# A change to a kernel

A Trainium2 kernel in Tile. Each change is traced through the code before it is run; then its result is given, and at the end why.

## The inputs

From the reference program:

~~~python
kernel_name = 'mk_xattn_ffn_d2_seqx_r8_22d154'
~~~

The reference program's inputs, by name, type and shape:

~~~text
x: float32 [32, 56, 256]
ctx_2048: float32 [32, 1500, 256]
mask_BxS2_bk0: bool [32, 1500]
L0_xattn_decay: float32 []
L0_xattn_W_in: float32 [256, 256]
L0_xattn_b_in: float32 [256]
L0_xattn_W_out: float32 [256, 256]
L0_xattn_b_out: float32 [256]
L0_xattn_gamma: float32 [256]
L0_xattn_beta: float32 [256]
L0_ffn_gate_w: float32 [16, 256]
L0_ffn_w_gate: float32 [16, 176, 256]
L0_ffn_w_up: float32 [16, 176, 256]
L0_ffn_w_down: float32 [16, 256, 176]
L1_ffn_gate_w: float32 [2, 256]
L1_ffn_w_gate: float32 [2, 1024, 256]
L1_ffn_w_up: float32 [2, 1024, 256]
L1_ffn_w_down: float32 [2, 256, 1024]
~~~

## The kernel

This version passes the check below. Lines that stand in the diff are not repeated here, as marked.

~~~python
from contextlib import ExitStack
import concourse.bass as bass
import concourse.tile as tile
from concourse import mybir
from concourse.masks import make_identity
# ... lines 6 to 11 stand in the diff
PSUM = bass.MemoryType.PSUM
DRAM = bass.MemoryType.DRAM
P = 128
B, S, D, T = 32, 56, 256, 1500
KD = D // P
NP = B // 2
GP = 4
NG = NP // GP
TOK = 2 * S
GT = GP * TOK
TA = 11
TM = P * TA
# ... lines 24 to 32 stand in the diff
@with_exitstack
def xattn_ffn_kernel(
    ctx: ExitStack,
    tc: tile.TileContext,
    x: bass.AP,
    cx: bass.AP,
    mask: bass.AP,
    decay: bass.AP,
    w_in: bass.AP,
    b_in: bass.AP,
    w_out: bass.AP,
    b_out: bass.AP,
    gamma: bass.AP,
    beta: bass.AP,
    gw0: bass.AP,
    wg0: bass.AP,
    wu0: bass.AP,
    wd0: bass.AP,
    gw1: bass.AP,
    wg1: bass.AP,
    wu1: bass.AP,
    wd1: bass.AP,
    out: bass.AP,
):
    nc = tc.nc
    V, A, PE, G = nc.vector, nc.scalar, nc.tensor, nc.gpsimd
# ... lines 59 to 64 stand in the diff
    make_identity(nc, ident)
    flip = const.tile([P, P], F32, name="flip")
    G.memset(flip, 0.0)
    G.affine_select(
        out=flip, in_=flip, compare_op=ALU.not_equal, fill=1.0,
        base=-(P - 1), pattern=[[1, P]], channel_multiplier=1,
    )
    ones = const.tile([P, P], F32, name="ones")
# ... lines 73 to 83 stand in the diff
            out=c[:, 0:TA, :], in_=cx[b, 0:TM, :].rearrange("(p j) d -> p j d", j=TA)
        )
        nc.sync.dma_start(out=c[0:TR, TA, :], in_=cx[b, TM:T, :])
        return c
    def chunk(j):
        return P if j < TA else TR
    def norm_scales(src, n):
        st = small.tile([P, GP, 6], F32, tag="st", name="st")
        mv = small.tile([P, GP, 2], F32, tag="mv", name="mv")
        rs = small.tile([P, GP], F32, tag="rs", name="rs")
        for q in range(n):
            V.bn_stats(out=st[:, q, :], in_=src[:, q, :])
            V.bn_aggr(out=mv[:, q, :], in_=st[:, q, :])
        A.activation(rs[:, :n], mv[:, :n, 1], AF.Sqrt, bias=eps)
        V.reciprocal(rs[:, :n], rs[:, :n])
        return mv, rs
    def norm(dst, src, n):
        mv, rs = norm_scales(src, n)
        for q in range(n):
            V.tensor_scalar(
# ... lines 104 to 113 stand in the diff
            kd = p1.tile([1, 4], F32, name="kd")
            nc.sync.dma_start(out=kd[:, 0:1], in_=decay)
            V.scalar_tensor_tensor(
                kd[:, 1:2], kd[:, 0:1], -1.0, kd[:, 0:1], ALU.mult, ALU.min
            )
            A.activation(kd[:, 1:2], kd[:, 1:2], AF.Exp)
            V.tensor_scalar(kd[:, 2:3], kd[:, 1:2], 1.0, None, ALU.add)
            V.reciprocal(kd[:, 2:3], kd[:, 2:3])
            V.tensor_scalar(kd[:, 3:4], kd[:, 0:1], 0.0, kd[:, 1:2], ALU.is_ge, ALU.max)
            V.tensor_tensor(kd[:, 3:4], kd[:, 3:4], kd[:, 2:3], ALU.mult)
            crow = p1.tile([1, T], F32, name="crow")
            V.tensor_tensor_scan(
                crow, kd[:, 3:4].to_broadcast([1, T]), ones[0:1, 0:1].to_broadcast([1, T]), 0.0,
                ALU.mult, ALU.add,
            )
            ccol = p1.tile([P, NCH], F32, name="ccol")
            xv = x.rearrange("(p h) s d -> h s p d", h=2)
            for h in range(2):
                nc.scalar.dma_start(out=xr[64 * h : 64 * h + S, :, :], in_=xv[h])
            nc.scalar.dma_start(out=gw0_sb, in_=gw0)
            nc.scalar.dma_start(out=gw1_sb, in_=gw1)
            win_sb = p1.tile([P, KD, D], F32, name="win_sb")
            wout_sb = p1.tile([P, KD, D], F32, name="wout_sb")
            bin_sb = p1.tile([P, KD], F32, name="bin_sb")
            bout_sb = p1.tile([1, D], F32, name="bout_sb")
            gam = p1.tile([P, D], F32, name="gam")
            bet = p1.tile([P, D], F32, name="bet")
            nc.scalar.dma_start(out=win_sb, in_=w_in)
            nc.scalar.dma_start(out=wout_sb, in_=w_out)
            nc.scalar.dma_start(out=bin_sb, in_=b_in)
            nc.scalar.dma_start(out=bout_sb, in_=b_out)
            nc.scalar.dma_start(out=gam, in_=gamma.partition_broadcast(P))
            nc.scalar.dma_start(out=bet, in_=beta.partition_broadcast(P))
            cz = p1.tile([P, NCH, 2 * B - 1], F32, name="cz")
            G.memset(cz, 0.0)
            cr = ps.tile([P, 512], F32, tag="ps", name="cr")
            crv = crow[:, TR:T].rearrange("o (p j) -> o j p", j=TA)
            for j in range(TA):
                PE.matmul(
                    cr[:, j : j + 1], lhsT=crv[:, j, :], rhs=ones[0:1, 0:1], start=True, stop=True
                )
            PE.matmul(
                cr[0:TR, TA : TA + 1], lhsT=crow[:, 0:TR], rhs=ones[0:1, 0:1],
                start=True, stop=True,
            )
            V.tensor_copy(ccol[:, 0:TA], cr[:, 0:TA])
            V.tensor_copy(ccol[0:TR, TA : TA + 1], cr[0:TR, TA : TA + 1])
            cf = ps.tile([P, 512], F32, tag="ps", name="cf")
            PE.matmul(cf[:, 0:TA], lhsT=flip, rhs=ccol[:, 0:TA], start=True, stop=True)
            for j in range(TA):
                V.tensor_copy(cz[:, j, B - 1 : B], cf[:, TA - 1 - j : TA - j])
            cg = ps.tile([P, 512], F32, tag="ps", name="cg")
            PE.matmul(
                cg[0:TR, 0:1], lhsT=flip[0:TR, P - TR : P], rhs=ccol[0:TR, TA : TA + 1],
                start=True, stop=True,
            )
# ... lines 170 to 181 stand in the diff
                        r = chunk(j)
                        PE.matmul(
                            acc[32 * g : 32 * g + 32, :],
                            lhsT=cz[0:r, j, B - 1 - b : 2 * B - 1 - b],
                            rhs=c[0:r, j, :],
# ... lines 187 to 193 stand in the diff
                for p in range(GP * g, GP * g + GP):
# ... lines 195 to 203 stand in the diff
            PE.matmul(cp[:, 0:1], lhsT=ones, rhs=cs, start=True, stop=True)
            call = p1.tile([P, 1], F32, name="call")
            V.tensor_copy(call, cp[:, 0:1])
            bcol = p1.tile([P, KD], F32, name="bcol")
            V.tensor_scalar(bcol, bin_sb, call, 1.0 / T, ALU.mult, ALU.mult)
            acc_sb = p1.tile([P, D], F32, name="acc_sb")
            V.tensor_copy(acc_sb, acc)
            sp = ps.tile([P, 512], F32, tag="ps", name="sp")
            for k in range(KD):
                PE.matmul(
                    sp[:, k * B : (k + 1) * B], lhsT=acc_sb[:, k * P : (k + 1) * P], rhs=sel4,
                    start=True, stop=True,
                )
            s_sb = p1.tile([P, KD, B], F32, name="s_sb")
            V.tensor_copy(s_sb.rearrange("p k b -> p (k b)"), sp[:, 0 : KD * B])
            hp = ps.tile([P, 512], F32, tag="ps", name="hp")
            h_sb = p1.tile([P, KD, B], F32, name="h_sb")
            for e in range(KD):
                for k in range(KD):
                    PE.matmul(
                        hp[:, e * B : (e + 1) * B],
                        lhsT=win_sb[:, k, e * P : (e + 1) * P], rhs=s_sb[:, k, :],
                        start=(k == 0), stop=(k == KD - 1),
                    )
            for e in range(KD):
                V.tensor_scalar(
                    h_sb[:, e, :], hp[:, e * B : (e + 1) * B], 1.0 / T, bcol[:, e : e + 1],
                    ALU.mult, ALU.add,
                )
            mp = ps.tile([P, 512], F32, tag="ps", name="mp")
            for k in range(KD):
                PE.matmul(
                    mp[0:B, 0:D], lhsT=h_sb[:, k, :], rhs=wout_sb[:, k, :],
                    start=(k == 0), stop=False,
                )
            PE.matmul(mp[0:B, 0:D], lhsT=ones[0:1, 0:B], rhs=bout_sb, start=False, stop=True)
            m_sb = p1.tile([B, D], F32, name="m_sb")
            V.tensor_copy(m_sb, mp[0:B, 0:D])
            for g in range(NG):
# ... lines 243 to 397 stand in the diff
                        )
                    p = GP * g + q
                    A.copy(
# ... lines 401 to 413 stand in the diff
    ) as ctp, tc.tile_pool(name="at2", bufs=2) as at2, tc.tile_pool(
        name="at_tr", bufs=2, space=PSUM
    ) as ptr, tc.tile_pool(name="at_sc", bufs=3, space=PSUM) as psc, tc.tile_pool(
        name="at_pt", bufs=2, space=PSUM
    ) as ppt, tc.tile_pool(name="at_o", bufs=1, space=PSUM) as po:
        def transposed(b):
            c = ctxs[b]
            cT = ctp.tile([P, KD, T], F32, tag="cT", name="cT")
            for k in range(KD):
                for n in range(3):
                    tp = ptr.tile([P, 512], F32, tag="tr", name="tp")
                    for jj in range(4):
                        r = chunk(4 * n + jj)
                        PE.transpose(
                            tp[:, jj * P : jj * P + r],
                            c[0:r, 4 * n + jj, k * P : (k + 1) * P],
                            ident[0:r, 0:r],
                        )
                    dst = cT[:, k, 512 * n : 512 * n + widths[n]]
                    if n == 1:
                        V.tensor_copy(dst, tp[:, 0 : widths[n]])
                    else:
                        A.copy(dst, tp[:, 0 : widths[n]])
            return cT
        def mask_terms(p):
            mu = at.tile([P, T], U8, tag="mu", name="mu")
            for h in range(2):
                nc.sync.dma_start(
                    out=mu[64 * h : 64 * h + 64, :], in_=mask[2 * p + h, :].partition_broadcast(64)
                )
            mf = at2.tile([P, T], F32, tag="mf", name="mf")
            G.tensor_scalar(
                mf[:, 0:TM].rearrange("q (j p) -> q j p", p=P),
                mu[:, 0:TM].rearrange("q (p j) -> q j p", j=TA),
                -1.0, BIG, ALU.add, ALU.mult,
            )
            G.tensor_scalar(mf[:, TM:T], mu[:, TM:T], -1.0, BIG, ALU.add, ALU.mult)
            return mf
        def scores(p, cTs, mf):
            sc = at2.tile([P, T], F32, tag="sc", name="sc")
            mx3 = small.tile([P, 4], F32, tag="mx3", name="mx3")
            for n in range(3):
                w = widths[n]
                cols = slice(512 * n, 512 * n + w)
                sp = psc.tile([P, 512], F32, tag="sp", name="sp")
                for k in range(KD):
                    for h in range(2):
                        PE.matmul(
                            sp[64 * h : 64 * h + 64, 0:w],
                            lhsT=xnp[:, k, p * P + 64 * h : p * P + 64 * h + 64],
                            rhs=cTs[h][:, k, cols],
                            start=(k == 0), stop=(k == KD - 1),
                        )
                V.tensor_tensor_reduce(
                    out=sc[:, cols], in0=sp[:, 0:w], in1=mf[:, cols], scale=1.0,
                    scalar=-3.0e38, op0=ALU.add, op1=ALU.max, accum_out=mx3[:, n : n + 1],
                )
            V.tensor_reduce(mx3[:, 3:4], mx3[:, 0:3], AX.X, ALU.max)
            return sc, mx3
        def attend(p, sc, mx3):
            nb = small.tile([P, 3], F32, tag="nb", name="nb")
            V.tensor_scalar(nb[:, 0:1], mx3[:, 3:4], -ISC, None, ALU.mult)
            A.activation(sc, sc, AF.Exp, bias=nb[:, 0:1], scale=ISC, accum_out=nb[:, 1:2])
            V.reciprocal(nb[:, 1:2], nb[:, 1:2])
            V.tensor_scalar(nb[:, 2:3], mx3[:, 3:4], -0.5 * BIG, None, ALU.is_gt)
            V.tensor_tensor(nb[:, 2:3], nb[:, 2:3], nb[:, 1:2], ALU.mult)
            pT = at.tile([P, NCH, P], F32, tag="pT", name="pT")
            for n in range(3):
                tp = ppt.tile([P, 512], F32, tag="pt", name="tp")
                for jj in range(4):
                    j = 4 * n + jj
                    r = chunk(j)
                    PE.transpose(
                        tp[0:r, jj * P : (jj + 1) * P], sc[:, j * P : j * P + r], ident
                    )
                full = 4 if n < 2 else 3
                V.tensor_copy(
                    pT[:, 4 * n : 4 * n + full, :].rearrange("p j c -> p (j c)"),
                    tp[:, 0 : full * P],
                )
                if full < 4:
                    V.tensor_copy(pT[0:TR, TA, :], tp[0:TR, 3 * P : 4 * P])
            op = po.tile([P, D], F32, tag="op", name="op")
            for j in range(NCH):
                r = chunk(j)
                for h in range(2):
                    PE.matmul(
                        op[64 * h : 64 * h + 64, :],
                        lhsT=pT[0:r, j, 64 * h : 64 * h + 64],
                        rhs=ctxs[2 * p + h][0:r, j, :],
                        start=(j == 0), stop=(j == NCH - 1),
                    )
            V.scalar_tensor_tensor(
                xr[:, p, :], op, nb[:, 2:3], xr[:, p, :], ALU.mult, ALU.add
            )
        mf = mask_terms(0)
        cTs = [transposed(0), transposed(1)]
        for p in range(NP):
            sc, mx3 = scores(p, cTs, mf)
            if p + 1 < NP:
                mf = mask_terms(p + 1)
                cTs = [transposed(2 * p + 2), transposed(2 * p + 3)]
            attend(p, sc, mx3)
            for h in range(2):
                del ctxs[2 * p + h]
# ... lines 519 to 562 stand in the diff
    import numpy as np
    import concourse.bacc as bacc
    from concourse.bass_utils import run_bass_kernel_spmd
    a = {k: np.asarray(v) for k, v in inputs.items()}
    def up(w, n):
        return _halves(w.reshape(n, D).T)
    def down(w, n):
        return w.transpose(0, 2, 1).reshape(n // P, P, D).transpose(1, 0, 2)
    feeds = [
        ("x", a["x"]),
        ("cx", a["ctx_2048"]),
        ("mask", a["mask_BxS2_bk0"]),
        ("decay", a["L0_xattn_decay"].reshape(1, 1)),
        ("w_in", _halves(a["L0_xattn_W_in"].T)),
        ("b_in", a["L0_xattn_b_in"].reshape(KD, P).T),
        ("w_out", _halves(a["L0_xattn_W_out"].T)),
        ("b_out", a["L0_xattn_b_out"].reshape(1, D)),
        ("gamma", a["L0_xattn_gamma"]),
        ("beta", a["L0_xattn_beta"]),
        ("gw0", _halves(a["L0_ffn_gate_w"].T)),
        ("wg0", up(a["L0_ffn_w_gate"], E0 * F0)),
        ("wu0", up(a["L0_ffn_w_up"], E0 * F0)),
        ("wd0", down(a["L0_ffn_w_down"], E0 * F0)),
        ("gw1", _halves(a["L1_ffn_gate_w"].T)),
        ("wg1", up(a["L1_ffn_w_gate"], E1 * F1)),
        ("wu1", up(a["L1_ffn_w_up"], E1 * F1)),
        ("wd1", down(a["L1_ffn_w_down"], E1 * F1)),
    ]
    nc = bacc.Bacc("TRN2", target_bir_lowering=False, num_devices=1)
    arrays, args = {}, []
    for name, v in feeds:
        v = np.ascontiguousarray(v)
        arrays[f"in_{name}"] = v
        args.append(
            nc.dram_tensor(
                f"in_{name}", v.shape, mybir.dt.from_np(v.dtype), kind="ExternalInput"
            ).ap()
        )
    args.append(nc.dram_tensor("out_0", (B, S, D), F32, kind="ExternalOutput").ap())
    with tile.TileContext(nc) as tc:
        xattn_ffn_kernel(tc, *args)
    r = run_bass_kernel_spmd(nc, [arrays], core_ids=[0])
    return r.results[0]["out_0"]
~~~

## The check

Each version is built for the chip and then run in the instruction-level simulator with its race detector on. The run must end, and the outputs must be finite and agree with the reference within bounds. A version can fail by a data race, a semaphore race, a deadlock, NaN or inf, wrong values, a read of memory that it has not written, or a refusal by the build. The simulator fills memory that was never written with NaN and refuses most reads of bytes that still belong to an earlier tile. Tile gives a tile its slot at its first write; tiles of one tag take their slots in the order in which the code first writes them, while other ready work may be reordered; a deadlock over slots is found when the kernel is built.

## Change 1, to the kernel above

~~~diff
--- before.py
+++ after.py
@@ -6,6 +6,7 @@
 from concourse._compat import with_exitstack
 F32 = mybir.dt.float32
 U8 = mybir.dt.uint8
+I32 = mybir.dt.int32
 AF = mybir.ActivationFunctionType
 ALU = mybir.AluOpType
 AX = mybir.AxisListType
@@ -24,9 +25,14 @@
 TR = T - TM
 NCH = TA + 1
 E0, F0, K0 = 16, 176, 6
-NF0 = E0 * F0 // P
-E1, F1 = 2, 1024
-NF1 = E1 * F1 // P
+E1, F1, K1 = 2, 1024, 1
+NQ1 = 4
+H0 = F0 // 2
+H1 = F1 // NQ1 // 2
+W0 = 2 * KD * F0 + 2 * D
+W1 = 2 * KD * (F1 // NQ1) + 2 * D
+NB0 = (B * S * K0 + E0 * (P - 1)) // P
+NB1 = (B * S * K1 + E1 * (P - 1)) // P
 EPS = 1e-5
 BIG = 1e30
 ISC = 1.0 / 16.0
@@ -59,6 +65,7 @@
     const = ctx.enter_context(tc.tile_pool(name="const", bufs=1))
     small = ctx.enter_context(tc.tile_pool(name="small", bufs=3))
     rows = ctx.enter_context(tc.tile_pool(name="rows", bufs=2))
+    allrows = ctx.enter_context(tc.tile_pool(name="allrows", bufs=1))
     cpool = ctx.enter_context(tc.tile_pool(name="ctx", bufs=4))
     dram = ctx.enter_context(tc.tile_pool(name="scratch", bufs=1, space=DRAM))
     ident = const.tile([P, P], F32, name="ident")
@@ -73,11 +80,23 @@
     G.memset(ones, 1.0)
     eps = const.tile([P, 1], F32, name="eps")
     G.memset(eps, EPS)
+    before = const.tile([P, P], F32, name="before")
+    G.memset(before, 1.0)
+    G.affine_select(
+        out=before, in_=before, compare_op=ALU.is_gt, fill=0.0,
+        base=0, pattern=[[1, P]], channel_multiplier=-1,
+    )
+    valid = const.tile([P, 1], F32, name="valid")
+    V.tensor_reduce(
+        valid, ident.rearrange("p (h s) -> p h s", s=64)[:, :, 0:S], AX.XY, ALU.add
+    )
+    row = const.tile([P, 1], F32, name="row")
+    V.tensor_reduce(row, before, AX.X, ALU.add)
+    V.tensor_scalar(row, row, -1.0, float(P - 1), ALU.mult, ALU.add)
     xr = const.tile([P, NP, D], F32, name="xr")
     G.memset(xr, 0.0)
     gw0_sb = const.tile([P, KD, E0], F32, name="gw0_sb")
     gw1_sb = const.tile([P, KD, E1], F32, name="gw1_sb")
-    xnp = const.tile([P, KD, NP * P], F32, name="xnp")
     def load_ctx(b):
         c = cpool.tile([P, NCH, D], F32, tag="ctx", name=f"ctx{b}")
         nc.sync.dma_start(
@@ -104,10 +123,203 @@
                 dst[:, q, :], src[:, q, :], mv[:, q, 0:1], rs[:, q : q + 1],
                 ALU.subtract, ALU.mult,
             )
+    def normed_rows(pool, tiles):
+        xn = pool.tile([P, len(tiles), D], F32, tag="all", name="xn")
+        for g in range(0, len(tiles), GP):
+            norm(xn[:, g : g + GP, :], xr[:, tiles[g] : tiles[g] + GP, :], GP)
+        return xn
+    def gate_probs(rt, ptr, pl, xn, n, gw, ne):
+        lp = pl.tile([P, 512], F32, tag="gu", name="lp")
+        for q in range(n):
+            tp = ptr.tile([P, 512], F32, tag="tr", name="tp")
+            for k in range(KD):
+                PE.transpose(tp[:, k * P : (k + 1) * P], xn[:, q, k * P : (k + 1) * P], ident)
+            xT = rows.tile([P, KD * P], F32, tag="xT", name="xT")
+            A.copy(xT, tp[:, 0 : KD * P])
+            for k in range(KD):
+                PE.matmul(
+                    lp[:, q * ne : (q + 1) * ne], lhsT=xT[:, k * P : (k + 1) * P],
+                    rhs=gw[:, k, :], start=(k == 0), stop=(k == KD - 1),
+                )
+        lv = lp[:, 0 : n * ne].rearrange("p (q e) -> p q e", e=ne)
+        mx = rt.tile([P, n], F32, name="mx")
+        V.tensor_reduce(mx, lv, AX.X, ALU.max)
+        pr = rt.tile([P, n, ne + 2], F32, name="pr")
+        V.memset(pr[:, :, ne : ne + 2], -1.0)
+        pv = pr[:, :, 0:ne]
+        V.tensor_tensor(pv, lv, mx.unsqueeze(2).to_broadcast([P, n, ne]), ALU.subtract)
+        A.activation(pv, pv, AF.Exp)
+        V.tensor_reduce(mx, pv, AX.X, ALU.add)
+        V.reciprocal(mx, mx)
+        V.tensor_tensor(pv, pv, mx.unsqueeze(2).to_broadcast([P, n, ne]), ALU.mult)
+        return pr
+    def places(rt, pl, sel, n, ne, kk, nb, wcols):
+        sf = sel.rearrange("p q e -> p (q e)")
+        rk = pl.tile([P, 512], F32, tag="gu", name="rk")
+        PE.matmul(rk[:, 0 : n * ne], lhsT=before, rhs=sf, start=True, stop=True)
+        tot = pl.tile([P, 512], F32, tag="gu", name="tot")
+        PE.matmul(tot[:, 0 : n * ne], lhsT=ones, rhs=sf, start=True, stop=True)
+        cnt = rt.tile([P, ne, n], F32, name="cnt")
+        V.tensor_copy(cnt, tot[:, 0 : n * ne].rearrange("p (q e) -> p e q", e=ne))
+        keep = rt.tile([P, ne, n], F32, name="keep")
+        G.memset(keep, 1.0)
+        G.memset(keep[:, :, 0:1], 0.0)
+        upto = rt.tile([P, ne, n], F32, name="upto")
+        V.tensor_tensor_scan(
+            upto.rearrange("p e q -> p (e q)"), keep.rearrange("p e q -> p (e q)"),
+            cnt.rearrange("p e q -> p (e q)"), 0.0, ALU.mult, ALU.add,
+        )
+        bi = rt.tile([P, ne], I32, name="bi")
+        V.tensor_scalar(bi, upto[:, :, n - 1], float(P - 1), None, ALU.add)
+        V.tensor_scalar(bi, bi, 7, None, ALU.logical_shift_right)
+        nbe = rt.tile([P, ne], F32, name="nbe")
+        V.tensor_copy(nbe, bi)
+        bend = rt.tile([P, ne], F32, name="bend")
+        V.tensor_tensor_scan(bend, ones[:, 0:ne], nbe, 0.0, ALU.mult, ALU.add)
+        first = rt.tile([P, ne], F32, name="first")
+        V.tensor_tensor(first, bend, nbe, ALU.subtract)
+        V.tensor_scalar(first, first, float(P), 1.0, ALU.mult, ALU.add)
+        V.tensor_tensor(upto, upto, cnt, ALU.subtract)
+        V.tensor_tensor(upto, upto, first.unsqueeze(2).to_broadcast([P, ne, n]), ALU.add)
+        pos = rt.tile([P, n, ne], F32, name="pos")
+        V.tensor_tensor(
+            pos, rk[:, 0 : n * ne].rearrange("p (q e) -> p q e", e=ne),
+            upto.rearrange("p e q -> p q e"), ALU.add,
+        )
+        V.tensor_tensor(pos, pos, sel, ALU.mult)
+        if kk > 1:
+            top = rt.tile([P, n, 8], F32, name="top")
+            for q in range(n):
+                V.max(out=top[:, q, :], in_=pos[:, q, :])
+            top = top[:, :, 0:kk]
+        else:
+            top = rt.tile([P, n, 1], F32, name="top")
+            V.tensor_reduce(top, pos, AX.X, ALU.add)
+        pad = rt.tile([P, 1], F32, name="pad")
+        V.tensor_scalar(pad, valid, -float(nb * P + 1), float(nb * P), ALU.mult, ALU.add)
+        to = rt.tile([P, n, kk], I32, name="to")
+        V.tensor_scalar(to, top, pad, None, ALU.add)
+        of = rt.tile([P, n, kk], I32, name="of")
+        V.tensor_scalar(of, top, -1.0, 0.0, ALU.add, ALU.max)
+        past = rt.tile([P, ne], F32, name="past")
+        V.tensor_scalar(past, bend, row, None, ALU.is_le)
+        ex = rt.tile([P, 1], F32, name="ex")
+        V.tensor_reduce(ex, past, AX.X, ALU.add)
+        V.tensor_scalar(ex, ex, float(ne - 1), float(wcols), ALU.min, ALU.mult)
+        ep = pl.tile([P, 512], F32, tag="gu", name="ep")
+        PE.transpose(ep[0:1, 0:P], ex, ident)
+        ei = rt.tile([1, P], I32, name="ei")
+        V.tensor_copy(ei, ep[0:1, 0:P])
+        return to, of, ei
+    def scatter_rows(name, xn, to, n, kk, nb):
+        xs = dram.tile([nb * P, D], F32, name=f"xs{name}")
+        for q in range(n):
+            for k in range(kk):
+                i = G.indirect_dma_start(
+                    out=xs, out_offset=bass.IndirectOffsetOnAxis(ap=to[:, q, k : k + 1], axis=0),
+                    in_=xn[:, q, :], in_offset=None,
+                    bounds_check=nb * P - 1, oob_is_err=False,
+                )
+                tc.declare_no_dep(i.ins, group=f"xs{name}", reason="no two rows have one place")
+                tc.add_to_no_dep_group(f"xs{name}", i.ins)
+        return xs
+    def expert_blocks(name, nb, xs, ei, w, nq, f, wk, ptr, pgu, pht, py):
+        fp = f // nq
+        h = fp // 2
+        doff = 2 * KD * fp
+        piece = doff + 2 * D
+        ys = dram.tile([nb * P, D], F32, name=f"ys{name}")
+        units = [(i, u) for i in range(nb) for u in range(nq)]
+        xT, at, hs, hT, y = {}, {}, {}, {}, {}
+        def rows_in(i):
+            xb = wk.tile([P, D], F32, tag="xb", name="xb")
+            nc.sync.dma_start(out=xb, in_=xs[i * P : (i + 1) * P, :])
+            tp = ptr.tile([P, 512], F32, tag="tr", name="tp")
+            for k in range(KD):
+                PE.transpose(tp[:, k * P : (k + 1) * P], xb[:, k * P : (k + 1) * P], ident)
+            xT[i] = wk.tile([P, KD * P], F32, tag="xbT", name="xbT")
+            A.copy(xT[i], tp[:, 0 : KD * P])
+        def gate_up(i, u):
+            if u == 0:
+                at[i] = PE.value_load(
+                    ei[0:1, i : i + 1], min_val=0, max_val=w.shape[1] - nq * piece
+                )
+            gu = pgu.tile([P, 512], F32, tag="gu", name="gu")
+            for k in range(KD):
+                PE.matmul(
+                    gu[:, 0 : 2 * fp], lhsT=xT[i][:, k * P : (k + 1) * P],
+                    rhs=w[:, bass.ds(at[i] + (u * piece + k * 2 * fp), 2 * fp)],
+                    start=(k == 0), stop=(k == KD - 1),
+                )
+            sg = wk.tile([P, fp], F32, tag="sg", name="sg")
+            A.activation(sg, gu[:, 0:fp], AF.Silu)
+            hs[i, u] = wk.tile([P, fp], F32, tag="hs", name="hs")
+            V.tensor_tensor(hs[i, u], sg, gu[:, fp : 2 * fp], ALU.mult)
+        def turn(i, u):
+            tp = pht.tile([P, 512], F32, tag="ht", name="tp")
+            a = hs.pop((i, u))
+            for c in range(2):
+                PE.transpose(tp[0:h, c * P : (c + 1) * P], a[:, c * h : (c + 1) * h], ident)
+            hT[i, u] = wk.tile([h, 2 * P], F32, tag="hT", name="hT")
+            V.tensor_copy(hT[i, u], tp[0:h, 0 : 2 * P])
+        def down(i, u):
+            if u == 0:
+                y[i] = py.tile([P, 512], F32, tag="y", name="y")
+            a = hT.pop((i, u))
+            for c in range(2):
+                PE.matmul(
+                    y[i][:, 0:D], lhsT=a[:, c * P : (c + 1) * P],
+                    rhs=w[0:h, bass.ds(at[i] + (u * piece + doff + c * D), D)],
+                    start=(u == 0 and c == 0), stop=(u == nq - 1 and c == 1),
+                )
+            if u == nq - 1:
+                yb = wk.tile([P, D], F32, tag="yb", name="yb")
+                A.copy(yb, y.pop(i)[:, 0:D])
+                nc.sync.dma_start(out=ys[i * P : (i + 1) * P, :], in_=yb)
+        with tc.manual_schedule(engines={mybir.EngineType.PE}):
+            rows_in(0)
+            for t in range(len(units) + 2):
+                if t < len(units):
+                    gate_up(*units[t])
+                if 0 <= t - 1 < len(units):
+                    turn(*units[t - 1])
+                if t < len(units) and units[t][1] == 0 and units[t][0] + 1 < nb:
+                    rows_in(units[t][0] + 1)
+                if t >= 2:
+                    down(*units[t - 2])
+        return ys
+    def gather_add(gp, tiles, ys, of, ws, kk):
+        for q, p in enumerate(tiles):
+            for k in range(kk):
+                yg = gp.tile([P, D], F32, tag="yg", name="yg")
+                G.indirect_dma_start(
+                    out=yg, out_offset=None, in_=ys,
+                    in_offset=bass.IndirectOffsetOnAxis(ap=of[:, q, k : k + 1], axis=0),
+                )
+                V.scalar_tensor_tensor(
+                    xr[:, p, :], yg, ws[:, q, k : k + 1], xr[:, p, :], ALU.mult, ALU.add
+                )
     with tc.tile_pool(name="w0", bufs=1) as w0p:
-        wg0_sb = w0p.tile([P, KD, E0 * F0], F32, name="wg0_sb")
-        wu0_sb = w0p.tile([P, KD, E0 * F0], F32, name="wu0_sb")
-        wd0_sb = w0p.tile([P, NF0, D], F32, name="wd0_sb")
+        w0_sb = w0p.tile([P, E0, W0], F32, name="w0_sb")
+        def load_up0(m, w):
+            for k in range(KD):
+                nc.sync.dma_start(
+                    out=w0_sb[:, :, (2 * k + m) * F0 : (2 * k + m + 1) * F0],
+                    in_=w[:, k, :].rearrange("p (e f) -> p e f", f=F0),
+                )
+        def load_down0(w):
+            for e in range(E0):
+                for c in range(2):
+                    r = 0
+                    while r < H0:
+                        f = e * F0 + c * H0 + r
+                        n = min(H0 - r, P - f % P)
+                        o = 2 * KD * F0 + c * D
+                        nc.sync.dma_start(
+                            out=w0_sb[r : r + n, e, o : o + D],
+                            in_=w[f % P : f % P + n, f // P, :],
+                        )
+                        r += n
         with tc.tile_pool(name="p1", bufs=1) as p1, tc.tile_pool(
             name="p1_ps", bufs=2, space=PSUM
         ) as ps, tc.tile_pool(name="p1_acc", bufs=1, space=PSUM) as psa:
@@ -170,12 +382,14 @@
             V.tensor_copy(cz[0:TR, TA, B - 1 : B], cg[0:TR, 0:1])
             acc = psa.tile([P, D], F32, name="acc")
             ncq = NCH // 4
-            w0_after = {12: (wg0_sb, wg0), 18: (wu0_sb, wu0), 24: (wd0_sb, wd0)}
+            w0_after = {
+                12: lambda: load_up0(0, wg0), 18: lambda: load_up0(1, wu0),
+                24: lambda: load_down0(wd0),
+            }
             for b in range(B):
                 c = load_ctx(b)
                 if b in w0_after:
-                    sb, w = w0_after[b]
-                    nc.sync.dma_start(out=sb, in_=w)
+                    w0_after[b]()
                 for m in range(ncq):
                     for g in range(4):
                         j = 4 * m + g
@@ -187,7 +401,7 @@
                             start=(b == 0 and m == 0),
                             stop=(b == B - 1 and m == ncq - 1),
                         )
-            xn0 = p1.tile([P, NP, D], F32, name="xn0")
+            xn0 = allrows.tile([P, NP, D], F32, tag="all", name="xn0")
             for g in range(NG):
                 gs = slice(GP * g, GP * g + GP)
                 norm(xn0[:, gs, :], xr[:, gs, :], GP)
@@ -195,9 +409,6 @@
                     G.tensor_tensor(xr[:, p, :], xr[:, p, :], bet, ALU.add)
             sel4 = p1.tile([P, B], F32, name="sel4")
             V.tensor_reduce(sel4, ident.rearrange("p (g b) -> p b g", b=B), AX.X, ALU.add)
-            selb = p1.tile([B, B, 64], F32, name="selb")
-            V.tensor_copy(selb, ident[0:B, 0:B].unsqueeze(2).to_broadcast([B, B, 64]))
-            selbf = selb.rearrange("q b s -> q (b s)")
             cs = p1.tile([P, 1], F32, name="cs")
             V.tensor_reduce(cs, cz[:, :, B - 1], AX.X, ALU.add)
             cp = ps.tile([P, 512], F32, tag="ps", name="cp")
@@ -243,155 +454,68 @@
                 gs = slice(GP * g, GP * g + GP)
                 for p in range(GP * g, GP * g + GP):
                     bp = ps.tile([P, 512], F32, tag="ps", name="bp")
-                    PE.matmul(
-                        bp[:, 0:D], lhsT=selbf[:, p * P : (p + 1) * P], rhs=m_sb,
-                        start=True, stop=True,
-                    )
+                    for h in range(2):
+                        PE.matmul(
+                            bp[64 * h : 64 * h + 64, 0:D],
+                            lhsT=ident[0:B, 2 * p + h : 2 * p + h + 1].to_broadcast([B, 64]),
+                            rhs=m_sb, start=True, stop=True,
+                        )
                     V.tensor_tensor(xn0[:, p, :], xn0[:, p, :], bp[:, 0:D], ALU.add)
                 norm(xn0[:, gs, :], xn0[:, gs, :], GP)
                 for p in range(GP * g, GP * g + GP):
                     G.tensor_tensor(xn0[:, p, :], xn0[:, p, :], gam, ALU.mult)
                     V.tensor_tensor(xr[:, p, :], xr[:, p, :], xn0[:, p, :], ALU.add)
         ctxs = {b: load_ctx(b) for b in range(4)}
-        def normed_rows(g):
-            xn = rows.tile([P, GP, D], F32, tag="xn", name="xn")
-            norm(xn, xr[:, GP * g : GP * g + GP, :], GP)
-            return xn
-        def experts(g, pools, nf, ne, xnT, wg, wu, wd, weight):
-            wk, pgu, py = pools
-            ys = [py.tile([P, GT], F32, tag=f"y{k}", name=f"y{k}") for k in range(KD)]
-            hs = {}
-            for i in range(nf + 1):
-                if i < nf:
-                    gp = pgu.tile([P, GT], F32, tag="gp", name="gp")
-                    up = pgu.tile([P, GT], F32, tag="up", name="up")
-                    for w, o in ((wg, gp), (wu, up)):
-                        for k in range(KD):
-                            PE.matmul(
-                                o, lhsT=w[:, k, i * P : (i + 1) * P], rhs=xnT[:, k, :],
-                                start=(k == 0), stop=(k == KD - 1),
-                            )
-                    sg = wk.tile([P, GT], F32, tag="sg", name="sg")
-                    A.activation(sg, gp, AF.Silu)
-                    V.tensor_tensor(sg, sg, up, ALU.mult)
-                    hh = wk.tile([P, GT], F32, tag="hh", name="hh")
-                    V.tensor_tensor(hh, sg, weight(i), ALU.mult)
-                    hs[i] = hh
-                if i > 0:
-                    hh = hs.pop(i - 1)
-                    for k in range(KD):
-                        PE.matmul(
-                            ys[k], lhsT=wd[:, i - 1, k * P : (k + 1) * P], rhs=hh,
-                            start=(i == 1), stop=(i == nf),
-                        )
-            return ys
-        def add_back(g, ys, yT, pm):
-            for k in range(KD):
-                A.copy(
-                    yT[:, k, :].rearrange("p (b s) -> p b s", s=64)[:, :, 0:S],
-                    ys[k].rearrange("p (b s) -> p b s", s=S),
-                )
-            for q in range(GP):
-                tp = pm.tile([P, 512], F32, tag="pm", name="tp")
-                for k in range(KD):
-                    PE.transpose(
-                        tp[:, k * P : (k + 1) * P], yT[:, k, q * P : (q + 1) * P], ident
-                    )
-                p = GP * g + q
-                V.tensor_tensor(xr[:, p, :], xr[:, p, :], tp[:, 0:D], ALU.add)
-        def group_T(wk, pm, xn):
-            xnT = wk.tile([P, KD, GT], F32, tag="xnT", name="xnT")
-            for q in range(GP):
-                tp = pm.tile([P, 512], F32, tag="pm", name="tp")
-                for k in range(KD):
-                    PE.transpose(
-                        tp[:, k * P : (k + 1) * P], xn[:, q, k * P : (k + 1) * P], ident
-                    )
-                for k in range(KD):
-                    V.tensor_copy(
-                        xnT[:, k, q * TOK : (q + 1) * TOK].rearrange("p (h s) -> p h s", s=S),
-                        tp[:, k * P : (k + 1) * P].rearrange("p (h s) -> p h s", s=64)[:, :, 0:S],
-                    )
-            return xnT
-        def gate_probs(pm, xnT, gw, ne):
-            lp = pm.tile([P, 512], F32, tag="pm", name="lp")
-            for q in range(GP):
-                for k in range(KD):
-                    PE.matmul(
-                        lp[0:TOK, q * ne : (q + 1) * ne],
-                        lhsT=xnT[:, k, q * TOK : (q + 1) * TOK], rhs=gw[:, k, :],
-                        start=(k == 0), stop=(k == KD - 1),
-                    )
-            lv = lp[0:TOK, 0 : GP * ne].rearrange("p (q e) -> p q e", e=ne)
-            mx = small.tile([TOK, GP], F32, tag="mx", name="mx")
-            V.tensor_reduce(mx, lv, AX.X, ALU.max)
-            pr = small.tile([TOK, GP, ne + 2], F32, tag=f"pr{ne}", name="pr")
-            V.memset(pr[:, :, ne : ne + 2], -1.0)
-            pv = pr[:, :, 0:ne]
-            V.tensor_tensor(pv, lv, mx.unsqueeze(2).to_broadcast([TOK, GP, ne]), ALU.subtract)
-            A.activation(pv, pv, AF.Exp)
-            V.tensor_reduce(mx, pv, AX.X, ALU.add)
-            V.reciprocal(mx, mx)
-            V.tensor_tensor(pv, pv, mx.unsqueeze(2).to_broadcast([TOK, GP, ne]), ALU.mult)
-            return pr
-        def spread(g, pm, wk, cw, ne):
-            tp = pm.tile([P, 512], F32, tag="pm", name="tp")
-            for q in range(GP):
-                PE.transpose(tp[0:ne, q * TOK : (q + 1) * TOK], cw[:, q, :], ident[0:TOK, 0:TOK])
-            cT = wk.tile([ne, GT], F32, tag="cT", name="cT")
-            V.tensor_copy(cT, tp[0:ne, 0:GT])
-            cd = dram.tile([ne, GT], F32, tag=f"cw{ne}_{g}", name=f"cw{ne}_{g}")
-            nc.sync.dma_start(out=cd, in_=cT)
-            return cd
-        with tc.tile_pool(name="f0", bufs=2) as wk, tc.tile_pool(
-            name="f0y", bufs=1
-        ) as yp, tc.tile_pool(name="f0c", bufs=6) as cwp, tc.tile_pool(
-            name="f0_gu", bufs=2, space=PSUM
-        ) as pgu, tc.tile_pool(name="f0_y", bufs=1, space=PSUM) as py, tc.tile_pool(
-            name="f0_m", bufs=2, space=PSUM
-        ) as pm:
-            yT = yp.tile([P, KD, GP * P], F32, name="yT")
-            G.memset(yT, 0.0)
-            def route0(g):
-                xnT = group_T(wk, pm, normed_rows(g))
-                pr = gate_probs(pm, xnT, gw0_sb, E0)
-                m8 = small.tile([TOK, GP, 8], F32, tag="m8", name="m8")
-                rp = small.tile([TOK, GP, E0 + 2], F32, tag="rp", name="rp")
+        tiles = list(range(NP))
+        with tc.tile_pool(name="f0", bufs=3) as wk, tc.tile_pool(
+            name="f0r", bufs=1
+        ) as rt, tc.tile_pool(name="f0g", bufs=8) as gp, tc.tile_pool(
+            name="f0_tr", bufs=2, space=PSUM
+        ) as ptr, tc.tile_pool(name="f0_gu", bufs=2, space=PSUM) as pgu, tc.tile_pool(
+            name="f0_ht", bufs=2, space=PSUM
+        ) as pht, tc.tile_pool(name="f0_y", bufs=2, space=PSUM) as py:
+            xn = normed_rows(allrows, tiles)
+            pr = gate_probs(rt, ptr, pgu, xn, NP, gw0_sb, E0)
+            m8 = rt.tile([P, NP, 8], F32, name="m8")
+            rp = rt.tile([P, NP, E0 + 2], F32, name="rp")
+            for q in range(NP):
+                V.max(out=m8[:, q, :], in_=pr[:, q, 0:E0])
+            V.memset(m8[:, :, K0:8], -1.0)
+            for q in range(NP):
+                V.match_replace(
+                    out=rp[:, q, :], in_to_replace=m8[:, q, :], in_values=pr[:, q, :],
+                    imm_value=-2.0,
+                )
+            sel = rt.tile([P, NP, E0], F32, name="sel")
+            V.tensor_scalar(sel, rp[:, :, 0:E0], -1.5, valid, ALU.is_lt, ALU.mult)
+            to, of, ei = places(rt, pgu, sel, NP, E0, K0, NB0, W0)
+            xs = scatter_rows("0", xn, to, NP, K0, NB0)
+            cw = rt.tile([P, NP, E0], F32, name="cw")
+            V.tensor_tensor(cw, pr[:, :, 0:E0], sel, ALU.mult)
+            fresh = rt.tile([P, NP, E0], F32, tag="keep", name="fresh")
+            G.memset(fresh, 1.0)
+            G.memset(fresh[:, :, 0:1], 0.0)
+            nth = rt.tile([P, NP, E0], F32, tag="upto", name="nth")
+            V.tensor_tensor_scan(
+                nth.rearrange("p q e -> p (q e)"), fresh.rearrange("p q e -> p (q e)"),
+                sel.rearrange("p q e -> p (q e)"), 0.0, ALU.mult, ALU.add,
+            )
+            ws = rt.tile([P, NP, K0], F32, name="ws")
+            one = rt.tile([P, NP, E0], F32, tag="cnt", name="one")
+            for k in range(K0):
+                V.scalar_tensor_tensor(one, nth, float(K0 - k), cw, ALU.is_equal, ALU.mult)
+                V.tensor_reduce(ws[:, :, k], one, AX.X, ALU.add)
+            ys = expert_blocks(
+                "0", NB0, xs, ei, w0_sb.rearrange("p e w -> p (e w)"), 1, F0,
+                wk, ptr, pgu, pht, py,
+            )
+            gather_add(gp, tiles, ys, of, ws, K0)
+            xnp = allrows.tile([P, KD, NP * P], F32, tag="all", name="xnp")
+            for g in range(NG):
+                xn = rows.tile([P, GP, D], F32, tag="xn", name="xn")
+                norm(xn, xr[:, GP * g : GP * g + GP, :], GP)
                 for q in range(GP):
-                    V.max(out=m8[:, q, :], in_=pr[:, q, 0:E0])
-                V.memset(m8[:, :, K0:8], -1.0)
-                for q in range(GP):
-                    V.match_replace(
-                        out=rp[:, q, :], in_to_replace=m8[:, q, :], in_values=pr[:, q, :],
-                        imm_value=0.0,
-                    )
-                cw = small.tile([TOK, GP, E0], F32, tag="cw0", name="cw")
-                V.tensor_tensor(cw, pr[:, :, 0:E0], rp[:, :, 0:E0], ALU.subtract)
-                return xnT, spread(g, pm, wk, cw, E0)
-            def weight0(cd):
-                def one(i):
-                    t = cwp.tile([P, GT], F32, tag="cwb", name="cwb")
-                    r = 0
-                    while r < P:
-                        e = (i * P + r) // F0
-                        n = min(P, (e + 1) * F0 - i * P) - r
-                        nc.sync.dma_start(
-                            out=t[r : r + n, :], in_=cd[e, :].partition_broadcast(n)
-                        )
-                        r += n
-                    return t
-                return one
-            routed = route0(0)
-            for g in range(NG):
-                ahead = route0(g + 1) if g + 1 < NG else None
-                xnT, cd = routed
-                ys = experts(
-                    g, (wk, pgu, py), NF0, E0, xnT, wg0_sb, wu0_sb, wd0_sb, weight0(cd)
-                )
-                add_back(g, ys, yT, pm)
-                xn = normed_rows(g)
-                for q in range(GP):
-                    tp = pm.tile([P, 512], F32, tag="pm", name="tp")
+                    tp = ptr.tile([P, 512], F32, tag="tr", name="tp")
                     for k in range(KD):
                         PE.transpose(
                             tp[:, k * P : (k + 1) * P], xn[:, q, k * P : (k + 1) * P], ident
@@ -401,13 +525,19 @@
                         xnp[:, :, p * P : (p + 1) * P],
                         tp[:, 0:D].rearrange("p (k c) -> p k c", c=P),
                     )
-                routed = ahead
     w1p = ctx.enter_context(tc.tile_pool(name="w1", bufs=1))
-    wg1_sb = w1p.tile([P, KD, E1 * F1], F32, name="wg1_sb")
-    wu1_sb = w1p.tile([P, KD, E1 * F1], F32, name="wu1_sb")
-    wd1_sb = w1p.tile([P, NF1, D], F32, name="wd1_sb")
-    for sb, w in ((wg1_sb, wg1), (wu1_sb, wu1), (wd1_sb, wd1)):
-        nc.gpsimd.dma_start(out=sb, in_=w)
+    w1_sb = w1p.tile([P, E1 * NQ1, W1], F32, name="w1_sb")
+    fq = F1 // NQ1
+    for m, w in ((0, wg1), (1, wu1)):
+        for k in range(KD):
+            nc.gpsimd.dma_start(
+                out=w1_sb[:, :, (2 * k + m) * fq : (2 * k + m + 1) * fq],
+                in_=w[:, k, :].rearrange("p (e f) -> p e f", f=fq),
+            )
+    nc.gpsimd.dma_start(
+        out=w1_sb[:, :, 2 * KD * fq : W1].rearrange("p e (c d) -> p e c d", d=D),
+        in_=wd1.rearrange("p (e c) d -> p e c d", c=2),
+    )
     widths = [512, 512, T - 1024]
     with tc.tile_pool(name="at", bufs=1) as at, tc.tile_pool(
         name="ctxT", bufs=3
@@ -519,44 +649,37 @@
                 if 2 * p + h + 4 < B:
                     ctxs[2 * p + h + 4] = load_ctx(2 * p + h + 4)
     ov = out.rearrange("(p h) s d -> h s p d", h=2)
-    with tc.tile_pool(name="f1", bufs=2) as wk, tc.tile_pool(
-        name="f1y", bufs=1
-    ) as yp, tc.tile_pool(name="f1c", bufs=2) as cwp, tc.tile_pool(
-        name="f1_gu", bufs=2, space=PSUM
-    ) as pgu, tc.tile_pool(name="f1_y", bufs=1, space=PSUM) as py, tc.tile_pool(
-        name="f1_m", bufs=2, space=PSUM
-    ) as pm:
-        yT = yp.tile([P, KD, GP * P], F32, name="yT1")
-        G.memset(yT, 0.0)
-        def route1(g):
-            xnT = group_T(wk, pm, normed_rows(g))
-            pr = gate_probs(pm, xnT, gw1_sb, E1)
-            cw = small.tile([TOK, GP, E1], F32, tag="cw1", name="cw")
-            V.tensor_tensor(cw[:, :, 0:1], pr[:, :, 0:1], pr[:, :, 1:2], ALU.is_ge)
-            V.tensor_tensor(cw[:, :, 1:2], pr[:, :, 1:2], pr[:, :, 0:1], ALU.is_gt)
-            V.tensor_tensor(cw, cw, pr[:, :, 0:E1], ALU.mult)
-            cd = spread(g, pm, wk, cw, E1)
-            ws = []
-            for e in range(E1):
-                t = cwp.tile([P, GT], F32, tag=f"cwb{e}", name=f"cwb{e}")
-                nc.sync.dma_start(out=t, in_=cd[e, :].partition_broadcast(P))
-                ws.append(t)
-            return xnT, ws
-        routed = route1(0)
+    tiles = list(range(NP))
+    with tc.tile_pool(name="f1", bufs=3) as wk, tc.tile_pool(
+        name="f1r", bufs=1
+    ) as rt, tc.tile_pool(name="f1g", bufs=8) as gp, tc.tile_pool(
+        name="f1_tr", bufs=2, space=PSUM
+    ) as ptr, tc.tile_pool(name="f1_gu", bufs=2, space=PSUM) as pgu, tc.tile_pool(
+        name="f1_ht", bufs=2, space=PSUM
+    ) as pht, tc.tile_pool(name="f1_y", bufs=2, space=PSUM) as py:
+        xn = normed_rows(allrows, tiles)
+        pr = gate_probs(rt, ptr, pgu, xn, NP, gw1_sb, E1)
+        sel = rt.tile([P, NP, E1], F32, name="sel")
+        V.tensor_tensor(sel[:, :, 0:1], pr[:, :, 0:1], pr[:, :, 1:2], ALU.is_ge)
+        V.tensor_tensor(sel[:, :, 1:2], pr[:, :, 1:2], pr[:, :, 0:1], ALU.is_gt)
+        V.tensor_scalar(sel, sel, valid, None, ALU.mult)
+        cw = rt.tile([P, NP, E1], F32, name="cw")
+        V.tensor_tensor(cw, sel, pr[:, :, 0:E1], ALU.mult)
+        ws = rt.tile([P, NP, K1], F32, name="ws")
+        V.tensor_reduce(ws, cw, AX.X, ALU.add)
+        to, of, ei = places(rt, pgu, sel, NP, E1, K1, NB1, NQ1 * W1)
+        xs = scatter_rows("1", xn, to, NP, K1, NB1)
+        ys = expert_blocks(
+            "1", NB1, xs, ei, w1_sb.rearrange("p e w -> p (e w)"), NQ1, F1,
+            wk, ptr, pgu, pht, py,
+        )
+        gather_add(gp, tiles, ys, of, ws, K1)
         for g in range(NG):
-            ahead = route1(g + 1) if g + 1 < NG else None
-            xnT, ws = routed
-            ys = experts(
-                g, (wk, pgu, py), NF1, E1, xnT, wg1_sb, wu1_sb, wd1_sb,
-                lambda i: ws[i // (F1 // P)],
-            )
-            add_back(g, ys, yT, pm)
             for h in range(2):
                 nc.sync.dma_start(
                     out=ov[h][:, GP * g : GP * g + GP, :],
                     in_=xr[64 * h : 64 * h + S, GP * g : GP * g + GP, :],
                 )
-            routed = ahead
 def _halves(w):
     return w.reshape(KD, P, -1).transpose(1, 0, 2)
 def kernel(**inputs):
~~~

### Trace

1. The diff, in order.
- Constants: I32, K1=1, NQ1=4, H0=88, H1=128, W0=1216, W1=1536, NB0, NB1.
- Pool `allrows` (bufs 1, tag "all", 16384 B); new `before`, `valid`, `row`; `xnp` leaves `const`.
- Helpers: `normed_rows`, `gate_probs`, `places`, `scatter_rows` (DRAM `xs`), `expert_blocks` (DRAM `ys`, PSUM tags tr/gu/ht/y), `gather_add`.
- Weights: `w0_sb` [128,16,1216] and `w1_sb` [128,8,1536].
- p1: `xn0` moves to `allrows`; `selb` becomes a broadcast identity column.
- f0 and f1: dense experts become routed blocks.

2. Do the block counts suffice? NB0 = (32*56*6 + 16*127)//128 = 12784//128 = 99. NB1 = (1792+254)//128 = 15. The sum of ceil(count/128) over experts never exceeds these. `ei` has 128 columns, more than 99. Closed.

3. SBUF in f0, in bytes. Const: 4*512 + 3*32 + 16384 + 128 + 32 = 18688. Small: 224*3 = 672. Rows: 2*(1024+4096) = 10240. Allrows 16384, ctx 49152, w0 77824. Sum 172960. f0: wk 3*(1024+1024+704+704+1024+1024) = 16512; rt 11584; gp 8192. Total 209248 against 208 KiB = 212992, by the Trainium skill's SBUF page, which gives that figure as approximate. It fits, with 3744 left.
The attention phase: 95136 + w1 49152 + at 7648 + ctxT 36000 + at2 24064 = 212000. The earlier version kept `xnp` in const, had 3264 B more in small, 2048 B less in rows and 576 B less in const, so it summed to 212640. The new total is 640 B lower.

4. PSUM. f0 and f1 each take 2+2+2+2 = 8 banks. The widest writes are 2*fp = 352 and 512 fp32 columns, and `lp` holds 16*16 = 256. Each stays inside one bank.

5. Do the weight columns match? Layer 0: gate k at 2k*176, up k at (2k+1)*176, so `k * 2 * fp` = 352k holds gate then up. `doff` = 704, piece = 1216 = W0, and max_val = 15*1216. `load_down0`, e=0, c=1: f=88, n=min(88,40)=40 from chunk 0 partition 88, then 48 rows from chunk 1. Last, e=15, c=1: f=2728, f%P=40, n=88, chunk 21. Rows 88 to 127 of the down part stay unwritten, but the read is `w[0:h, ...]` with h=88. Layer 1: expert quarter e' takes wd1 chunks 2e', 2e'+1, and wcols is 4*1536. Matches.

6. Are the routing constants right? `before` keeps j-p > 0, so row sums are 127-p and `row` becomes p. The matmul with lhsT=before gives the count over smaller partitions. `upto` scans q within each expert because `keep` is 0 at q=0. `bi` = (total+127)>>7. `first` = 128*(start block)+1. For a valid row `pad` = -1 and `to` = position-1. For a pad row `pad` = nb*128, above `bounds_check=nb * P - 1`, so it is dropped. `of` becomes 0 there with zero weight. Top places descend, so entry k is the (6-k)-th selected expert, and `nth == K0-k` agrees. `match_replace` on 18 columns absorbs the two -1 fillers in the padding columns.

7. Tag order in `allrows`: xn0, xn, xnp, then xn in f1. Each predecessor's last reader precedes the successor's first write in the code. Does a Python reference such as `xT[i]` hold a slot? The passing p1 keeps `cr`, `cf`, `cg` named under tag "ps" with bufs 2, so a name holds nothing; release follows the accessors. No cycle.

8. PE under `manual_schedule`. t=0: rows_in(0), gate_up 0, rows_in(1). t=1: gate_up 1, turn 0, rows_in(2). t=2: gate_up 2, turn 1, rows_in(3), down 0. t=50: gate_up 50, turn 49, rows_in(51), down 48. The end: t=99 turn 98, down 97; t=100 down 98. gu of t reuses the bank of t-2, freed by Silu and the multiply. hT holds at most two live tiles of three. In layer 1 `y[i]` stays open for four units with two slots, and its first matmul alone has start. No wait points forward.

9. The `bp` matmuls: lhsT is a [32,64] broadcast of an identity column, with outputs at partitions 0 and 64. The halves cover different quadrants, so neither start clears the other's bits, as the Trainium skill's PSUM page states the zero region. The value is m_sb row 2p+h. On a zero-step stationary operand the Trainium skill does not say.

10. Scatters: 96 indirect writes to `xs` in a no-dependency group. Do two write one row? Places are unique by step 6, and the DMA page's uniqueness demand holds. Whether the group keeps the read edge to `rows_in` rests on the builder and is left open.

11. Who writes every byte of `xs` before `nc.sync.dma_start(out=xb, in_=xs[i * P : (i + 1) * P, :])`? `xs = dram.tile([nb * P, D], ...)` is followed only by the scatters; no memset or fill exists. Layer 0 has 99*128 = 12672 rows. Valid tokens are 1792 and each writes 6 rows: 10752. So 1920 rows are never written, whatever the inputs. Block 98 is loaded even if no expert uses it, and the last block of an expert whose count is not a multiple of 128 has a written head and unwritten tail.

12. Does anything shield those rows? `xb` receives the NaN fill, `PE.transpose` reads all 128 rows of it, and `A.copy(xT[i], ...)` carries it on; then the gate/up matmul, Silu, multiply, second transpose and down matmul run on it. If the transpose moves data exactly, NaN stays in its own token column, then its own row of `ys`. The gather reads only real places, or row 0, which is real because the first nonempty expert begins at block 0. So the final output could stay finite. If the transpose is computed as a product with identity, NaN*0 spreads over the block. The Trainium skill gives `out = in.T @ identity` and does not settle which. In both cases NaN appears on the way, in SBUF and PSUM operands.

13. Layer 1: 15*128 = 1920 rows and 1792 written, so 128 rows again are unwritten. The same condition, met later.

14. Weighing. Space, banks, layouts, ranks and slot order close. The open points are the no-dependency group and the broadcast stationary operand, both only possible faults. The unwritten rows of `xs` are certain on every schedule, and the first load covering one brings the NaN fill into the transpose and activation path. The expected first report is a non-finite value on the way; a report as an unwritten read is the near alternative, and a pass remains possible only if intermediate NaN is tolerated and stays in its row.

Verdict before the run: it produces NaN or inf (chance of passing: 34 in 100).

### Result

The version produced NaN or inf.

~~~text
NonfiniteError: xs0_1310 has 29952 nan elements, 91.40625%
~~~

## Trying a fix

Step 11 found it: 29952 of 32768 elements is 117 of 128 rows of 256 columns, so a block read from xs0 has 11 written rows. A repair must write every row finitely before the scatters; `scatter_rows` serves both layers, so step 13's rows are mended too.

~~~diff
--- before.py
+++ after.py
@@ -214,4 +214,10 @@
     def scatter_rows(name, xn, to, n, kk, nb):
         xs = dram.tile([nb * P, D], F32, name=f"xs{name}")
+        for i0 in range(0, nb, n):
+            m = min(n, nb - i0)
+            nc.sync.dma_start(
+                out=xs[i0 * P : (i0 + m) * P, :].rearrange("(j p) d -> p j d", p=P),
+                in_=xn[:, 0:m, :],
+            )
         for q in range(n):
             for k in range(kk):
~~~

Seven fills cover the 99 blocks of layer 0 and one covers the 15 of layer 1. Filler rows hold finite normalized rows, are never gathered, and need no extra SBUF. The fills stay outside the no-dependency group, so scatters should wait for them. The main risk is that the group drops that wait for later scatters, which would be a race; later routing and expert code is also still unproven. Chance of passing: 69 in 100.

The patched version passed the check.

The run confirms that filling `xs` stops the NaN report and that the fills and the group raise no race; the patched version was not run on a chip. The patch cures the fault: padding becomes finite copies of `xn`. It costs extra writes and makes the scatters wait for them. "must write every row finitely before the scatters" is too strict: only rows that no scatter writes need it, and only before the block load that reads them.

## Why change 1 failed

The deciding rule, that never-written memory holds NaN, comes from the check, and the result agrees with it. A scatter defines only the rows that its indices name, while a block load reads all 128. The earlier dense kernel had no `xs`.

On a chip the padding would be stale bytes. The gate/up and down matmuls keep each token in its own row, and the gather reads only real places, or row 0 with zero weight. Harm would turn on whether a stale NaN crosses rows in `PE.transpose`; not run.

The trace in hindsight. Step 11 decided it; its counts and those of step 13 hold when recounted. Step 12 left open whether NaN in padding is tolerated. The result settles that the check objects already at the DRAM tensor `xs0`, so how the transpose treats NaN did not matter to this report. The patched version's pass also closes, for the simulator only, the doubts of steps 9 and 10 about the broadcast stationary operand and the no-dependency group.

To carry over. When a change scatters rows into a buffer padded to whole blocks and then loads whole blocks, compare the rows written with the rows read, and find which instruction fills the padding before the load that reads it.
